# A change to a kernel

A Trainium2 kernel in raw Bass. Each change is traced through the code before it is run; then its result is given, and at the end why.

## The inputs

The reference program's inputs, by name, type and shape:

~~~text
x: float32 [16, 128, 128]
ctx_1024: float32 [16, 128, 128]
L0_xattn_Wq: float32 [128, 128]
L0_xattn_bq: float32 [128]
L0_xattn_Wk: float32 [128, 128]
L0_xattn_bk: float32 [128]
L0_xattn_Wv: float32 [128, 128]
L0_xattn_bv: float32 [128]
L0_xattn_Wo: float32 [128, 128]
L0_xattn_bo: float32 [128]
L0_ffn_Wr: float32 [128, 16]
L0_ffn_Wg: float32 [16, 128, 64]
L0_ffn_Wu: float32 [16, 128, 64]
L0_ffn_Wd: float32 [16, 64, 128]
L0_ffn_Sg: float32 [128, 128]
L0_ffn_Su: float32 [128, 128]
L0_ffn_Sd: float32 [128, 128]
~~~

## The kernel

This version passes the check below. Parts that the changes do not touch are left out, as marked.

~~~python
from contextlib import ExitStack
import numpy as np
import concourse.bass as bass
from concourse import mybir
F32 = mybir.dt.float32
F32R = mybir.dt.float32r
F16 = mybir.dt.float16
BF16 = mybir.dt.bfloat16
ALU = mybir.AluOpType
ACT = mybir.ActivationFunctionType
AX_X = mybir.AxisListType.X
P = 128
H, DH = 16, 8
HG = 4
NHG = H // HG
NB = 2
T = NB * P
E, FE = 16, 64
NCH = E * FE // P + 1
SHARED = NCH - 1
PAIRS = SHARED // 2
EPS = 1e-5
BIAS_A = 1000.0
BIAS_SCALE = 16384.0
SPLIT_SLOPES = 7
SMALL_SLOPES = 4
SROWS = 4 * DH
ZROWS = 96
AROWS = ZROWS + 2
def at_start(i):
    return isinstance(i, int) and i == 0
def slopes():
    hh = np.arange(1, H + 1, dtype=np.float32)
    return np.exp(-np.power(np.float32(5000.0), (hh - 1) / (H - 1) * np.float32(0.8))).astype(np.float32)
def constants():
    i = np.arange(P)
    dist = ((BIAS_A + np.abs(i[:, None] - i[None, :])) / BIAS_SCALE).astype(np.float16)
    return {"c_ident": np.eye(P, dtype=np.float32), "c_dist": dist}
def xattn_moe_kernel(nc, x, ctxT, wqkvoT, bqk, bv, bo, wgT, wuT, wd, wr, c_ident, c_dist, out):
    NG = x.shape[1] // NB
# ... lines 41 to 45 left out
    with stack:
        def sb(name, shape, dt=F32):
            return stack.enter_context(nc.sbuf_tensor(name, shape, dt))
        def psum(name, shape):
            return stack.enter_context(nc.psum_tensor(name, shape, F32))
        def sem(name):
            return stack.enter_context(nc.semaphore(name))
# ... lines 53 to 61 left out
        wr_hi, wr_lo = sb("wr_hi", [P, E], F32R), sb("wr_lo", [P, E], F32R)
        ident, ident16 = sb("ident", [P, P]), sb("ident16", [P, P], F16)
        dist16 = sb("dist16", [P, P], F16)
        slope_hi = sb("slope_hi", [P, SPLIT_SLOPES, P], F16)
        slope_lo = sb("slope_lo", [P, SPLIT_SLOPES, P], F16)
        slope_small = sb("slope_small", [P, SMALL_SLOPES, P], BF16)
        neg_half, eps_sb = sb("neg_half", [P, NB]), sb("eps_sb", [P, NB])
# ... lines 69 to 72 left out
        xn, xnT = sb("xn", [P, NB, P]), sb("xnT", [P, T])
        qk_parts = sb("qk_parts", [P, 4, 2, T], F16)
        stacks_sb = sb("stacks_sb", [AROWS, H, 2, T], F16)
        qs, ks = stacks_sb[:, :, 0], stacks_sb[:, :, 1]
        v_aug = sb("v_aug", [P, NB, 2, 4, 32])
        nmax = sb("nmax", [P, NB, H])
        nsplit = sb("nsplit", [P, NB, 2, H], F16)
        nmT = sb("nmT", [2 * H, NB, P], F16)
        probs = sb("probs", [P, NB, H * P])
        pv_sb = sb("pv_sb", [P, 4 * P])
        rden = sb("rden", [P, 4, 4])
        attn, attnT = sb("attn", [P, P]), sb("attnT", [P, P])
        xb = sb("xb", [P, NB, P])
        stats2, mv2 = sb("stats2", [P, NB, 6]), sb("mv2", [P, NB, 2])
        ve2, rstd2 = sb("ve2", [P, NB]), sb("rstd2", [P, NB])
        x2n = sb("x2n", [P, NB, P])
        x2_hi, x2_lo = sb("x2_hi", [P, T], F32R), sb("x2_lo", [P, T], F32R)
        lmax, lsh, le = sb("lmax", [P, NB]), sb("lsh", [P, NB, E]), sb("le", [P, NB, E])
        lsum, lrec = sb("lsum", [P, NB]), sb("lrec", [P, NB])
        pr = sb("pr", [P, NB, E + 8])
        top8, drop8 = sb("top8", [P, NB, 8]), sb("drop8", [P, NB, 8])
        rest = sb("rest", [P, NB, E + 8])
        cw = sb("cw", [P, NB, E])
        cwT = sb("cwT", [E, T])
        crep = sb("crep", [P, NCH - 1, T])
        th, tg = sb("th", [P, 2, T]), sb("tg", [P, 2, T])
        hid = sb("hid", [P, NCH, T])
        carrier, pool_carrier = sb("carrier", [P, 1]), sb("pool_carrier", [P, 2])
        cw_dram = nc.dram_tensor("cw_dram", [NG, E, T], F32, kind="Internal").ap()
        ps_s = [psum("ps_s0", [P, 512]), psum("ps_s1", [P, 512])]
        ps_st = [psum("ps_st0", [P, 512]), psum("ps_st1", [P, 512])]
        ps_pv = psum("ps_pv", [P, 512])
        ps_up = [psum("ps_up0", [P, 2, T]), psum("ps_up1", [P, 2, T])]
        ps_dn = psum("ps_dn", [P, T])
        ps_nm = ps_s[0][0:2 * H, 0:P // 2].bitcast(F16)
        ps_qk, ps_v = ps_st[1], ps_s[1][:, 0:T]
        ps_x2T, ps_lg, ps_cwT = ps_st[0][:, 0:T], ps_st[0][:, T:T + NB * E], ps_pv[0:E, 0:T]
        ps_xT = ps_s[0][:, T:2 * T]
        ps_aT, ps_o = ps_pv[:, 0:P], ps_pv[:, P:2 * P]
        s_x, s_wqkvo, s_small, s_const, s_wexp = (sem(n) for n in ("s_x", "s_wqkvo", "s_small", "s_const", "s_wexp"))
        s_ctx, s_stack, s_cwd, s_crep, s_out = (sem(n) for n in ("s_ctx", "s_stack", "s_cwd", "s_crep", "s_out"))
        s_nm = [sem("s_nm0"), sem("s_nm1")]
        pool_setup, dve_setup, act_setup = sem("pool_setup"), sem("dve_setup"), sem("act_setup")
        xT_mm, qk_mm, v_mm, s_mm, nm_mm, st_mm, pv_mm, pvT_mm, aT_mm, o_mm, x2T_mm, lg_mm, cwT_mm, up_mm, dn_mm = (
            sem(n) for n in ("xT_mm", "qk_mm", "v_mm", "s_mm", "nm_mm", "st_mm", "pv_mm", "pvT_mm", "aT_mm", "o_mm",
                             "x2T_mm", "lg_mm", "cwT_mm", "up_mm", "dn_mm"))
        xT_sb, qkhi_sb, nm_sb, exp_sb, pvev_sb, aT_sb, x2hi_sb, lexp_sb, cwT_sb, tanh_sb = (
            sem(n) for n in ("xT_sb", "qkhi_sb", "nm_sb", "exp_sb", "pvev_sb", "aT_sb", "x2hi_sb", "lexp_sb", "cwT_sb",
                             "tanh_sb"))
        st1_sb, mv1_sb, xn_sb, qklo_sb, v_sb, max_sb, nh_sb, ns_sb, rden_sb, attn_sb, x1_sb, st2_sb, mv2_sb, x2n_sb = (
            sem(n) for n in ("st1_sb", "mv1_sb", "xn_sb", "qklo_sb", "v_sb", "max_sb", "nh_sb", "ns_sb", "rden_sb",
                             "attn_sb", "x1_sb", "st2_sb", "mv2_sb", "x2n_sb"))
        x2lo_sb, lmax_sb, lsh_sb, route_sb, cw_sb, tg_sb, hid_sb, y_sb = (
            sem(n) for n in ("x2lo_sb", "lmax_sb", "lsh_sb", "route_sb", "cw_sb", "tg_sb", "hid_sb", "y_sb"))
        ve1_sb, rstd1_sb, xb_sb, ve2_sb, rstd2_sb, hc_sb, pairs_sb, ctx_sb = (
            sem(n) for n in ("ve1_sb", "rstd1_sb", "xb_sb", "ve2_sb", "rstd2_sb", "hc_sb", "pairs_sb", "ctx_sb"))
        own = sem("pool_own")
        stack_pads = sem("stack_pads")
        LATE_DOWN = 5
        ROUTE = 6
        def run_steps(eng, step):
            step(0, 1, 2, 3)
            with eng.Fori(1, NG - 3) as k:
                step(k, k + 1, k + 2, k + 3)
            step(NG - 3, NG - 2, NG - 1, None)
            step(NG - 2, NG - 1, None, None)
            step(NG - 1, None, None, None)
        block = stack.enter_context(nc.Block())
        @block.sync
        def _(sp):
            def stacks(p):
                if not at_start(p):
                    sp.wait_ge(st_mm, 2 * NHG * p)
                sp.wait_ge(pairs_sb, 3 * p + 3)
                if at_start(p):
                    sp.wait_ge(stack_pads, 3)
                for t in range(4):
                    sp.dma_start(stacks_sb[DH * t:DH * (t + 1)].rearrange("d h k t -> d h (k t)"),
                                 qk_parts[:, t].rearrange("p k t -> p (k t)")).then_inc(s_stack, 16)
            def shift_rows(a, b):
                sp.wait_ge(nm_sb, 2 * a + b + 1)
                sp.dma_start(qs[ZROWS:AROWS, :, b * P:(b + 1) * P], nmT[:, b, :]).then_inc(s_nm[b], 16)
            def spread_weights(f):
                if not at_start(f):
                    sp.wait_ge(hc_sb, PAIRS * f)
                sp.wait_ge(cwT_sb, f + 1)
                sp.dma_start(cw_dram[f], cwT[:]).then_inc(s_cwd, 16)
                sp.wait_ge(s_cwd, 16 * f + 16)
                for odd in range(2):
                    src = bass.AP(cw_dram.tensor, f * (E * T) + odd * T, [[0, FE], [2 * T, E // 2], [1, T]])
                    sp.dma_start(crep[FE * odd:FE * (odd + 1), :, :], src).then_inc(s_crep, 16)
            def store(f):
                sp.wait_ge(y_sb, f + 1)
                sp.dma_start(out[:, bass.ds(f * NB, NB), :], x1_all[:, bass.ds(f * NB, NB), :]).then_inc(s_out, 16)
            def step(f, a, p, q):
                if a is not None:
                    shift_rows(a, 0)
                if f is not None:
                    spread_weights(f)
                if a is not None:
                    shift_rows(a, 1)
                if f is not None and not at_start(f):
                    store(f - 1)
                if p is not None:
                    stacks(p)
            sp.dma_start(x_all[:, 0:NB, :], x[:, 0:NB, :]).then_inc(s_x, 16)
# ... lines 179 to 199 left out
        def _(pe):
            mm = nc.tensor.matmul
            def project_x(p):
                pe.wait_ge(xn_sb, p + 1)
                if at_start(p):
                    pe.wait_ge(s_const, 32)
                for b in range(NB):
                    last = nc.tensor.transpose(ps_xT[:, b * P:(b + 1) * P], xn[:, b, :], ident[:])
                last.then_inc(xT_mm, 1)
            def project_q(p):
                pe.wait_ge(xT_sb, p + 1)
                if at_start(p):
                    pe.wait_ge(dve_setup, 2)
                    pe.wait_ge(s_wqkvo, 32)
                mm(ps_qk[:, 0:T], wT[:, 0, :], xnT[:], start=True, stop=True)
            def project_k(p):
                if at_start(p):
                    pe.wait_ge(s_ctx, 16)
                elif isinstance(p, int) and p == 1:
                    pe.wait_ge(s_ctx, 32)
                mm(ps_qk[:, T:2 * T], wT[:, 1, :], ctx_all[:, bass.ds(p * T, T)], start=True, stop=True).then_inc(qk_mm, 1)
            def project_v(p):
                pe.wait_ge(ctx_sb, p + 1)
                if not at_start(p):
                    pe.wait_ge(max_sb, 2 * NHG * p)
                for b in range(NB):
                    last = mm(ps_v[:, b * P:(b + 1) * P], ctx_g[:, b * P:(b + 1) * P], wT[:, 2, :], start=True, stop=True)
                last.then_inc(v_mm, 1)
            def scores(a, b, g, p=None):
                bank, n = ps_s[g % 2], 2 * NHG * a + NHG * b + g
                if b == 0 and g == 0:
                    pe.wait_ge(s_stack, 64 * a + 64)
                    if p is not None:
                        pe.wait_ge(xT_sb, p + 1)
                    if at_start(a):
                        pe.wait_ge(own, 8)
                        pe.wait_ge(stack_pads, 3)
                elif b == 0 and g == 1:
                    pe.wait_ge(v_sb, a + 1)
                else:
                    pe.wait_ge(max_sb, n - 1)
                    if b == 1 and g == 0:
                        pe.wait_ge(nm_sb, 2 * a + 1)
                if g == 0:
                    mm(bank[:], dist16[:], slope_hi[:, 0:HG, :], start=True, stop=False, skip_group_check=True)
                for h in range(HG * g, HG * g + HG):
                    o = (h - HG * g) * P
                    last = mm(bank[:, o:o + P], qs[0:ZROWS, h, b * P:(b + 1) * P], ks[0:ZROWS, h, b * P:(b + 1) * P],
                              start=(g > 0), stop=True, skip_group_check=True)
                last.then_inc(s_mm, 1)
            def shift_T(a, b):
                pe.wait_ge(ns_sb, 2 * a + b + 1)
                nc.tensor.transpose(ps_nm, nsplit[:, b, :, :].rearrange("p s h -> p (s h)"), ident16[:]).then_inc(nm_mm, 1)
            def scores_T(a, b, g, f=None, p=None):
                bank = ps_st[g % 2]
                if f is not None:
                    pe.wait_ge(lsh_sb, f + 1)
                if p is not None:
                    pe.wait_ge(qklo_sb, 2 * p + 2)
                if at_start(a) and b == 0:
                    if g >= 2:
                        pe.wait_ge(exp_sb, g - 1)
                else:
                    pe.wait_ge(exp_sb, 2 * NHG * a + NHG * b + g - 1)
                if g == 0:
                    pe.wait_ge(s_nm[b], 16 * a + 16)
                h0, first = HG * g, True
                n_split = min(max(SPLIT_SLOPES - h0, 0), HG)
                n_small = min(max(SPLIT_SLOPES + SMALL_SLOPES - h0, 0), HG) - n_split
                if n_split:
                    for part in (slope_hi, slope_lo):
                        mm(bank[:, 0:n_split * P], dist16[:], part[:, h0:h0 + n_split, :], start=first, stop=False,
                           skip_group_check=True)
                        first = False
                if n_small:
                    j = h0 + n_split - SPLIT_SLOPES
                    mm(bank[:, n_split * P:(n_split + n_small) * P], dist16[:], slope_small[:, j:j + n_small, :],
                       start=first, stop=False, skip_group_check=True)
                    first = False
                for h in range(h0, h0 + HG):
                    o = (h - h0) * P
                    last = mm(bank[:, o:o + P], ks[:, h, b * P:(b + 1) * P], qs[:, h, b * P:(b + 1) * P],
                              start=first, stop=True, skip_group_check=True)
                    first = False
                last.then_inc(st_mm, 1)
            def weigh_values(a, b, f=None):
                pe.wait_ge(exp_sb, 2 * NHG * a + NHG * (b + 1))
                if b == 0:
                    pe.wait_ge(v_sb, a + 1)
                if f is not None:
                    pe.wait_ge(cwT_sb, f + 1)
                if not (at_start(a) and b == 0):
                    pe.wait_ge(x1_sb, 2 * a + b)
                for r in range(2):
                    n = (3, 1)[r]
                    for c in range(4):
                        h = 3 * c if r == 0 else 12 + c
                        last = mm(ps_pv[32 * c:32 * c + 32, r * 3 * P:(r * 3 + n) * P], v_aug[:, b, r, c, :],
                                  probs[:, b, h * P:(h + n) * P], start=True, stop=True, skip_group_check=True)
                last.then_inc(pv_mm, 1)
            def values_T(a, b):
                pe.wait_ge(pvev_sb, 2 * a + b + 1)
                for l in range(4):
                    last = nc.tensor.transpose(ps_pv[:, l * P:(l + 1) * P], pv_sb[:, l * P:(l + 1) * P], ident[:])
                last.then_inc(pvT_mm, 1)
            def attention_T(a, b):
                pe.wait_ge(attn_sb, 2 * a + b + 1)
                nc.tensor.transpose(ps_aT, attn[:], ident[:]).then_inc(aT_mm, 1)
            def project_out(a, b):
                pe.wait_ge(aT_sb, 2 * a + b + 1)
                mm(ps_o, attnT[:], wT[:, 3, :], start=True, stop=True).then_inc(o_mm, 1)
            def expert_in_T(f):
                pe.wait_ge(x2n_sb, NB * f + NB)
                for b in range(NB):
                    last = nc.tensor.transpose(ps_x2T[:, b * P:(b + 1) * P], x2n[:, b, :], ident[:])
                last.then_inc(x2T_mm, 1)
            def router(f):
                for b in range(NB):
                    for n, (u, w) in enumerate(((x2_lo, wr_hi), (x2_hi, wr_lo), (x2_hi, wr_hi))):
                        last = mm(ps_lg[:, b * E:(b + 1) * E], u[:, b * P:(b + 1) * P], w[:], start=(n == 0), stop=(n == 2))
                last.then_inc(lg_mm, 1)
            def weights_T(f):
                pe.wait_ge(cw_sb, f + 1)
                for b in range(NB):
                    last = nc.tensor.transpose(ps_cwT[:, b * P:(b + 1) * P], cw[:, b, :], ident[:])
                last.then_inc(cwT_mm, 1)
            def up(f, c):
                if c == 0:
                    pe.wait_ge(x2hi_sb, f + 1)
                    if at_start(f):
                        pe.wait_ge(act_setup, 3)
                        pe.wait_ge(dve_setup, 5)
                if not (at_start(f) and c < 2):
                    pe.wait_ge(hid_sb, NCH * f + max(c - 1, 0))
                gate_up = ((wg_hi, wg_lo), (wu_hi, wu_lo))
                for k, weights in enumerate(gate_up):
                    for n, w in enumerate(weights):
                        mm(ps_up[c % 2][:, k, :], w[:, c, :], x2_hi[:], start=(k == 0 and n == 0), stop=False,
                           skip_group_check=True)
                if c == 0:
                    pe.wait_ge(x2lo_sb, f + 1)
                for k, (hi, _) in enumerate(gate_up):
                    last = mm(ps_up[c % 2][:, k, :], hi[:, c, :], x2_lo[:], start=False, stop=True, skip_group_check=True)
                last.then_inc(up_mm, 1)
            def down(f, chunks):
                for c in chunks:
                    if c == 0:
                        if at_start(f):
                            pe.wait_ge(pool_setup, 1)
                        else:
                            pe.wait_ge(y_sb, f)
                    if c == SHARED:
                        pe.wait_ge(hid_sb, NCH * f + NCH)
                    elif c % 2 == 0:
                        pe.wait_ge(hc_sb, PAIRS * f + c // 2 + 1)
                    for b in range(NB):
                        last = mm(ps_dn[:, b * P:(b + 1) * P], hid[:, c, b * P:(b + 1) * P], wd_sb[:, c, :],
                                  start=(c == 0 and b == 0), stop=(c == SHARED), skip_group_check=True)
                    last.then_inc(dn_mm, 1)
            def step(f, a, p, q):
                fs, as_, ps, qs_ = f is not None, a is not None, p is not None, q is not None
                late = fs and not at_start(f)
                def late_down(*chunks):
                    if late: down(f - 1, chunks)
                if as_: scores(a, 0, 0, p)
                late_down(5)
                if as_: scores(a, 0, 1)
                if ps:
                    project_q(p)
                    project_k(p)
                if as_: scores(a, 0, 2)
                if fs: expert_in_T(f)
                if as_: scores(a, 0, 3)
                late_down(6)
                if fs:
                    up(f, 0)
                    up(f, 1)
                if as_: shift_T(a, 0)
                if fs: router(f)
                late_down(7)
                if fs:
                    up(f, 2)
                    up(f, 3)
                if as_:
                    scores_T(a, 0, 0, f=f)
                    scores(a, 1, 0)
                    scores_T(a, 0, 1, p=p)
                    scores(a, 1, 1)
                late_down(8)
                if fs: weights_T(f)
                if as_:
                    scores_T(a, 0, 2)
                    scores(a, 1, 2)
                if fs: up(f, 4)
                if as_:
                    scores_T(a, 0, 3)
                    scores(a, 1, 3)
                if as_: weigh_values(a, 0, f)
                if as_: shift_T(a, 1)
                if fs: up(f, 5)
                if as_: values_T(a, 0)
                if fs: up(f, 6)
                if ps: project_v(p)
                if as_:
                    attention_T(a, 0)
                    scores_T(a, 1, 0)
                    project_out(a, 0)
                    scores_T(a, 1, 1)
                if fs: up(f, 7)
                if as_: scores_T(a, 1, 2)
                if qs_: project_x(q)
                if as_: scores_T(a, 1, 3)
                if fs: down(f, (0, 1))
                if as_:
                    weigh_values(a, 1)
                if fs: down(f, (2,))
                if as_: values_T(a, 1)
                if fs: down(f, (3, 4))
                if as_: attention_T(a, 1)
                if fs: up(f, 8)
                if as_: project_out(a, 1)
            step(None, None, None, 0)
            step(None, None, 0, 1)
            step(None, 0, 1, 2)
            run_steps(pe, step)
            down(NG - 1, range(LATE_DOWN, NCH))
        @block.scalar
        def _(act):
            fn = nc.scalar.activation
            def x_T(p):
                act.wait_ge(xT_mm, p + 1)
                fn(xnT[:], ps_xT, ACT.Copy).then_inc(xT_sb, 1)
            def qk_high(p):
                act.wait_ge(qk_mm, p + 1)
                if at_start(p):
                    act.wait_ge(dve_setup, 2)
                else:
                    act.wait_ge(s_stack, 64 * p)
                for k in range(2):
                    fn(qk_parts[:, 0, k, :], ps_qk[:, k * T:(k + 1) * T], ACT.Identity, bias=bqk_sb[:, k:k + 1]).then_inc(qkhi_sb, 1)
            def shift_copy(a, b):
                act.wait_ge(nm_mm, 2 * a + b + 1)
                if not at_start(a):
                    act.wait_ge(s_nm[b], 16 * a)
                fn(nmT[:, b, :], ps_nm, ACT.Copy).then_inc(nm_sb, 1)
            def exponential(a, b, g):
                act.wait_ge(st_mm, 2 * NHG * a + NHG * b + g + 1)
                if g == 0 and not at_start(a):
                    act.wait_ge(pv_mm, 2 * a + b - 1)
                fn(probs[:, b, g * HG * P:(g + 1) * HG * P], ps_st[g % 2][:], ACT.Exp).then_inc(exp_sb, 1)
            def values_copy(a, b):
                act.wait_ge(pv_mm, 2 * a + b + 1)
                if not (at_start(a) and b == 0):
                    act.wait_ge(pvT_mm, 2 * a + b)
                fn(pv_sb[:], ps_pv[:], ACT.Copy).then_inc(pvev_sb, 1)
            def attention_copy(a, b):
                act.wait_ge(aT_mm, 2 * a + b + 1)
                if not (at_start(a) and b == 0):
                    act.wait_ge(o_mm, 2 * a + b)
                fn(attnT[:], ps_aT, ACT.Copy).then_inc(aT_sb, 1)
            def x2_high(f):
                act.wait_ge(x2T_mm, f + 1)
                if not at_start(f):
                    act.wait_ge(up_mm, NCH * f)
                fn(x2_hi[:], ps_x2T, ACT.Copy).then_inc(x2hi_sb, 1)
            def router_exp(f):
                act.wait_ge(lsh_sb, f + 1)
                if not at_start(f):
                    act.wait_ge(route_sb, ROUTE * f)
                fn(le[:], lsh[:], ACT.Exp).then_inc(lexp_sb, 1)
            def weights_copy(f):
                act.wait_ge(cwT_mm, f + 1)
                if not at_start(f):
                    act.wait_ge(s_cwd, 16 * f)
                fn(cwT[:], ps_cwT, ACT.Copy).then_inc(cwT_sb, 1)
            def tanh(f, c):
                act.wait_ge(up_mm, NCH * f + c + 1)
                if not (at_start(f) and c < 2):
                    act.wait_ge(tg_sb, NCH * f + max(c - 1, 0))
                fn(th[:, c % 2, :], ps_up[c % 2][:, 0, :], ACT.Tanh, scale=0.5).then_inc(tanh_sb, 1)
            def step(f, a, p, q):
                fs, as_, ps, qs_ = f is not None, a is not None, p is not None, q is not None
                if fs: x2_high(f)
                if ps: qk_high(p)
                if fs: tanh(f, 0)
                if as_: shift_copy(a, 0)
                if fs:
                    tanh(f, 1)
                    router_exp(f)
                    tanh(f, 2)
                if as_: exponential(a, 0, 0)
                if fs: tanh(f, 3)
                if as_: exponential(a, 0, 1)
                if fs: weights_copy(f)
                if as_: exponential(a, 0, 2)
                if fs: tanh(f, 4)
                if as_:
                    exponential(a, 0, 3)
                    shift_copy(a, 1)
                    values_copy(a, 0)
                if fs:
                    tanh(f, 5)
                    tanh(f, 6)
                if as_:
                    attention_copy(a, 0)
                    exponential(a, 1, 0)
                    exponential(a, 1, 1)
                if fs: tanh(f, 7)
                if as_: exponential(a, 1, 2)
                if qs_: x_T(q)
                if as_:
                    exponential(a, 1, 3)
                    values_copy(a, 1)
                    attention_copy(a, 1)
                if fs: tanh(f, 8)
            nc.scalar.preload_act_table(ACT.Exp)
            step(None, None, None, 0)
            step(None, None, 0, 1)
            act.wait_ge(s_wexp, 64)
            fn(wg_hi[:], wg_sb[:], ACT.Copy).then_inc(act_setup, 1)
            fn(wu_hi[:], wu_sb[:], ACT.Copy).then_inc(act_setup, 1)
            fn(wr_hi[:], wr_sb[:], ACT.Copy).then_inc(act_setup, 1)
            step(None, 0, 1, 2)
            run_steps(act, step)
        @block.vector
        def _(dve):
            v = nc.vector
            def carry_wait():
                v.memset(carrier[:], 0.0)
            def norm1_stats(p):
                if at_start(p):
                    dve.wait_ge(s_x, 16)
                elif isinstance(p, int) and p == 1:
                    dve.wait_ge(s_x, 32)
                for b in range(NB):
                    v.bn_stats(stats1[:, b, :], x_all[:, p * NB + b, :]).then_inc(st1_sb, 1)
            def norm1_mean(p):
                dve.wait_ge(st1_sb, NB * p + NB)
                if not at_start(p):
                    dve.wait_ge(ve1_sb, p)
                carry_wait()
                for b in range(NB):
                    v.bn_aggr(mv1[:, b, :], stats1[:, b, :]).then_inc(mv1_sb, 1)
            def norm1(p):
                dve.wait_ge(rstd1_sb, p + 1)
                dve.wait_ge(mv1_sb, NB * p + NB)
                if not at_start(p):
                    dve.wait_ge(xT_mm, p)
                for b in range(NB):
                    last = v.tensor_scalar(xn[:, b, :], x_all[:, p * NB + b, :], mv1[:, b, 0:1], rstd1[:, b:b + 1],
                                           ALU.subtract, ALU.mult)
                last.then_inc(xn_sb, 1)
            def qk_low(p, k):
                dve.wait_ge(qkhi_sb, 2 * p + 2)
                if not at_start(p):
                    dve.wait_ge(s_stack, 64 * p)
                v.scalar_tensor_tensor(out=qk_parts[:, 1, k, :], in0=ps_qk[:, k * T:(k + 1) * T], scalar=bqk_sb[:, k:k + 1],
                                       in1=qk_parts[:, 0, k, :], op0=ALU.add, op1=ALU.subtract).then_inc(qklo_sb, 1)
            def values(p):
                dve.wait_ge(v_mm, p + 1)
                if not at_start(p):
                    dve.wait_ge(pv_mm, 2 * p)
                for b in range(NB):
                    for r, (h0, n) in enumerate(((0, 3), (12, 1))):
                        w = n * DH
                        src = ps_v[:, b * P + h0 * DH:b * P + h0 * DH + 4 * w].rearrange("p (c w) -> p c w", c=4)
                        bias = bv_rep[:, h0 * DH:h0 * DH + 4 * w].rearrange("p (c w) -> p c w", c=4)
                        last = v.tensor_tensor(v_aug[:, b, r, :, 0:w], src, bias, ALU.add)
                last.then_inc(v_sb, 1)
            def row_max(a, b, g):
                dve.wait_ge(s_mm, 2 * NHG * a + NHG * b + g + 1)
                v.tensor_reduce(nmax[:, b, HG * g:HG * g + HG], ps_s[g % 2][:].rearrange("p (h j) -> p h j", h=HG), AX_X, ALU.max,
                                negate=True).then_inc(max_sb, 1)
            def max_high(a, b):
                dve.wait_ge(max_sb, 2 * NHG * a + NHG * (b + 1))
                v.tensor_copy(nsplit[:, b, 0, :], nmax[:, b, :]).then_inc(nh_sb, 1)
            def max_low(a, b):
                dve.wait_ge(nh_sb, 2 * a + b + 1)
                v.tensor_tensor(nsplit[:, b, 1, :], nmax[:, b, :], nsplit[:, b, 0, :], ALU.subtract).then_inc(ns_sb, 1)
            def row_sums(a, b):
                dve.wait_ge(pvT_mm, 2 * a + b + 1)
                row = ps_pv[:].ap[0]
                v.reciprocal(rden[:], bass.AP(ps_pv, 24, [list(row), [P, 4], [32, 4]])).then_inc(rden_sb, 1)
            def normalise(a, b):
                row = ps_pv[:].ap[0]
                dve.wait_ge(rden_sb, 2 * a + b + 1)
                if not (at_start(a) and b == 0):
                    dve.wait_ge(aT_mm, 2 * a + b)
                v.tensor_tensor(attn[:, 0:96].rearrange("p (c l d) -> p l c d", c=4, l=3),
                                bass.AP(ps_pv, 0, [list(row), [P + DH, 3], [32, 4], [1, DH]]),
                                rden[:, 0:3, :].unsqueeze(3).to_broadcast([P, 3, 4, DH]), ALU.mult)
                v.tensor_tensor(attn[:, 96:128].rearrange("p (c d) -> p c d", c=4),
                                bass.AP(ps_pv, 3 * P, [list(row), [32, 4], [1, DH]]),
                                rden[:, 3, :].unsqueeze(2).to_broadcast([P, 4, DH]), ALU.mult).then_inc(attn_sb, 1)
            def residual1(a, b):
                dve.wait_ge(o_mm, 2 * a + b + 1)
                dve.wait_ge(xb_sb, a + 1)
                v.tensor_tensor(x1_all[:, a * NB + b, :], ps_o, xb[:, b, :], ALU.add).then_inc(x1_sb, 1)
            def norm2_stats(a, b):
                dve.wait_ge(x1_sb, 2 * a + b + 1)
                carry_wait()
                v.bn_stats(stats2[:, b, :], x1_all[:, a * NB + b, :]).then_inc(st2_sb, 1)
            def norm2_mean(a, b):
                dve.wait_ge(st2_sb, 2 * a + b + 1)
                if not at_start(a):
                    dve.wait_ge(ve2_sb, 2 * a + b - 1)
                carry_wait()
                v.bn_aggr(mv2[:, b, :], stats2[:, b, :]).then_inc(mv2_sb, 1)
            def norm2(a, b):
                dve.wait_ge(rstd2_sb, 2 * a + b + 1)
                dve.wait_ge(mv2_sb, 2 * a + b + 1)
                if not at_start(a):
                    dve.wait_ge(x2T_mm, a)
                v.tensor_scalar(x2n[:, b, :], x1_all[:, a * NB + b, :], mv2[:, b, 0:1], rstd2[:, b:b + 1],
                                ALU.subtract, ALU.mult).then_inc(x2n_sb, 1)
            def x2_low(f):
                dve.wait_ge(x2hi_sb, f + 1)
                if not at_start(f):
                    dve.wait_ge(up_mm, NCH * f)
                v.tensor_tensor(x2_lo[:], ps_x2T, x2_hi[:].bitcast(F32), ALU.subtract).then_inc(x2lo_sb, 1)
            logits = ps_lg.rearrange("p (b e) -> p b e", b=NB)
            def router_max(f):
                dve.wait_ge(lg_mm, f + 1)
                v.tensor_reduce(lmax[:], logits, AX_X, ALU.max).then_inc(lmax_sb, 1)
            def router_shift(f):
                if not at_start(f):
                    dve.wait_ge(lexp_sb, f)
                dve.wait_ge(lmax_sb, f + 1)
                v.tensor_tensor(lsh[:], logits, lmax[:].unsqueeze(2).to_broadcast([P, NB, E]), ALU.subtract).then_inc(lsh_sb, 1)
            def route(f, i):
                if i == 0:
                    dve.wait_ge(lexp_sb, f + 1)
                else:
                    dve.wait_ge(route_sb, ROUTE * f + i)
                if i == 0:
                    last = v.tensor_reduce(lsum[:], le[:], AX_X, ALU.add)
                elif i == 1:
                    last = v.reciprocal(lrec[:], lsum[:])
                elif i == 2:
                    last = v.tensor_tensor(pr[:, :, 0:E], le[:], lrec[:].unsqueeze(2).to_broadcast([P, NB, E]), ALU.mult)
                elif i == 3:
                    carry_wait()
                    for b in range(NB):
                        last = v.max(top8[:, b, :], pr[:, b, 0:E])
                elif i == 4:
                    last = v.tensor_copy(drop8[:, :, 0:2], top8[:, :, 0:2])
                elif i == 5:
                    carry_wait()
                    for b in range(NB):
                        last = v.match_replace(rest[:, b, :], drop8[:, b, :], pr[:, b, :], 0.0)
                else:
                    if not at_start(f):
                        dve.wait_ge(cwT_mm, f)
                    v.tensor_tensor(cw[:], pr[:, :, 0:E], rest[:, :, 0:E], ALU.subtract).then_inc(cw_sb, 1)
                    return
                last.then_inc(route_sb, 1)
            def gate(f, c):
                dve.wait_ge(tanh_sb, NCH * f + c + 1)
                v.scalar_tensor_tensor(out=tg[:, c % 2, :], in0=th[:, c % 2, :], scalar=1.0, in1=ps_up[c % 2][:, 0, :],
                                       op0=ALU.add, op1=ALU.mult).then_inc(tg_sb, 1)
            def hidden(f, c):
                dve.wait_ge(tg_sb, NCH * f + c + 1)
                v.tensor_tensor(hid[:, c, :], tg[:, c % 2, :], ps_up[c % 2][:, 1, :], ALU.mult).then_inc(hid_sb, 1)
            def residual2(f):
                dve.wait_ge(dn_mm, NCH * f + NCH)
                x1 = x1_all[:, bass.ds(f * NB, NB), :]
                v.tensor_tensor(x1, ps_dn[:].rearrange("p (b d) -> p b d", b=NB), x1, ALU.add).then_inc(y_sb, 1)
            def step(f, a, p, q):
                fs, as_, ps, qs_ = f is not None, a is not None, p is not None, q is not None
                if as_: row_max(a, 0, 0)
                if fs: norm2(f, 1)
                if as_:
                    row_max(a, 0, 1)
                    row_max(a, 0, 2)
                if fs: x2_low(f)
                if as_:
                    row_max(a, 0, 3)
                    max_high(a, 0)
                    max_low(a, 0)
                if fs:
                    gate(f, 0)
                    hidden(f, 0)
                    gate(f, 1)
                    router_max(f)
                    hidden(f, 1)
                    router_shift(f)
                if ps: qk_low(p, 0)
                if fs: route(f, 0)
                if ps: qk_low(p, 1)
                if fs:
                    route(f, 1)
                    gate(f, 2)
                    route(f, 2)
                    hidden(f, 2)
                    route(f, 3)
                if as_: row_max(a, 1, 0)
                if fs: route(f, 4)
                if qs_: norm1_stats(q)
                if fs:
                    route(f, 5)
                    gate(f, 3)
                    route(f, 6)
                if as_: row_max(a, 1, 1)
                if fs: hidden(f, 3)
                if as_: row_max(a, 1, 2)
                if qs_: norm1_mean(q)
                if as_: row_max(a, 1, 3)
                if fs: gate(f, 4)
                if as_: max_high(a, 1)
                if fs: hidden(f, 4)
                if as_: max_low(a, 1)
                if fs:
                    if not at_start(f): residual2(f - 1)
                if qs_: norm1(q)
                if fs:
                    gate(f, 5)
                    hidden(f, 5)
                if as_:
                    row_sums(a, 0)
                    normalise(a, 0)
                if fs:
                    gate(f, 6)
                    hidden(f, 6)
                if as_: residual1(a, 0)
                if fs: gate(f, 7)
                if as_: norm2_stats(a, 0)
                if fs: hidden(f, 7)
                if as_:
                    norm2_mean(a, 0)
                    row_sums(a, 1)
                    norm2(a, 0)
                    normalise(a, 1)
                if ps: values(p)
                if as_:
                    residual1(a, 1)
                    norm2_stats(a, 1)
                if fs: gate(f, 8)
                if as_: norm2_mean(a, 1)
                if fs: hidden(f, 8)
            v.memset(stacks_sb[0:ZROWS, 0:H // 2].bitcast(F32), 0.0).then_inc(stack_pads, 1)
            v.memset(stacks_sb[0:ZROWS, H // 2:].bitcast(F32), 0.0).then_inc(stack_pads, 1)
            v.memset(ks[ZROWS:AROWS, :, :], 1.0).then_inc(stack_pads, 1)
            dve.wait_ge(s_wqkvo, 32)
            v.tensor_scalar(wT[:, 0, :], wT[:, 0, :], q_scale, None, ALU.mult).then_inc(dve_setup, 1)
            v.tensor_scalar(bqk_sb[:, 0:1], bqk_sb[:, 0:1], q_scale, None, ALU.mult).then_inc(dve_setup, 1)
            step(None, None, None, 0)
            step(None, None, 0, 1)
            dve.wait_ge(act_setup, 3)
            v.tensor_tensor(wg_lo[:], wg_sb[:], wg_hi[:].bitcast(F32), ALU.subtract).then_inc(dve_setup, 1)
            v.tensor_tensor(wu_lo[:], wu_sb[:], wu_hi[:].bitcast(F32), ALU.subtract).then_inc(dve_setup, 1)
            v.tensor_tensor(wr_lo[:], wr_sb[:], wr_hi[:].bitcast(F32), ALU.subtract).then_inc(dve_setup, 1)
            step(None, 0, 1, 2)
# ... lines 752 to 754 left out
        def _(pool):
            g = nc.gpsimd
            def carry_wait(place):
                g.tensor_tensor(pool_carrier[:, place:place + 1], neg_half[:, 0:1], neg_half[:, 0:1], ALU.add)
            def inverse_deviation1(q):
                pool.wait_ge(mv1_sb, NB * q + NB)
                g.tensor_tensor(ve1[:], mv1[:, :, 1], eps_sb[:], ALU.add).then_inc(ve1_sb, 1)
                pool.wait_ge(ve1_sb, q + 1)
                if not at_start(q):
                    pool.wait_ge(xn_sb, q)
                g.tensor_tensor(rstd1[:], ve1[:], neg_half[:], ALU.pow).then_inc(rstd1_sb, 1)
            def inverse_deviation2(a, b):
                pool.wait_ge(mv2_sb, 2 * a + b + 1)
                g.tensor_tensor(ve2[:, b:b + 1], mv2[:, b, 1:2], eps_sb[:, b:b + 1], ALU.add).then_inc(ve2_sb, 1)
                pool.wait_ge(ve2_sb, 2 * a + b + 1)
                if not at_start(a):
                    pool.wait_ge(x2n_sb, 2 * a + b - 1)
                g.tensor_tensor(rstd2[:, b:b + 1], ve2[:, b:b + 1], neg_half[:, b:b + 1], ALU.pow).then_inc(rstd2_sb, 1)
            def add_bo(a):
                if at_start(a):
                    pool.wait_ge(s_small, 32)
                    pool.wait_ge(s_x, 32)
                else:
                    pool.wait_ge(x1_sb, 2 * a)
                for b in range(NB):
                    last = g.tensor_tensor(xb[:, b, :], x_all[:, a * NB + b, :], bo_rep[:], ALU.add)
                last.then_inc(xb_sb, 1)
            def copy_ctx(p):
                if at_start(p):
                    pool.wait_ge(s_ctx, 16)
                else:
                    if isinstance(p, int) and p == 1:
                        pool.wait_ge(s_ctx, 32)
                    pool.wait_ge(v_mm, p)
                carry_wait(0)
                g.tensor_copy(ctx_g[:], ctx_all[:, bass.ds(p * T, T)]).then_inc(ctx_sb, 1)
            def pair_parts(p):
                pool.wait_ge(qkhi_sb, 2 * p + 2)
                pool.wait_ge(qklo_sb, 2 * p + 2)
                if not at_start(p):
                    pool.wait_ge(s_stack, 64 * p)
                carry_wait(1)
                g.tensor_copy(qk_parts[:, 2:4, 1, :], qk_parts[:, 0:2, 1, :]).then_inc(pairs_sb, 1)
                for i in range(2):
                    g.tensor_copy(qk_parts[:, 2 + i, 0, :], qk_parts[:, 1 - i, 0, :]).then_inc(pairs_sb, 1)
            def weigh_experts(f, pair):
                if pair == 0:
                    pool.wait_ge(s_crep, 32 * f + 32)
                pool.wait_ge(hid_sb, NCH * f + 2 * pair + 2)
                h2, c2 = hid[:, 2 * pair:2 * pair + 2, :], crep[:, 2 * pair:2 * pair + 2, :]
                g.tensor_tensor(h2, h2, c2, ALU.mult).then_inc(hc_sb, 1)
            def step(f, a, p, q):
                if f is not None and not at_start(f):
                    weigh_experts(f - 1, PAIRS - 1)
                if p is not None:
                    pair_parts(p)
                if q is not None:
                    inverse_deviation1(q)
                if a is not None:
                    add_bo(a)
                if p is not None:
                    copy_ctx(p)
                if f is not None:
                    for pair in range(PAIRS - 1):
                        weigh_experts(f, pair)
                if a is not None:
                    inverse_deviation2(a, 0)
                    inverse_deviation2(a, 1)
# ... lines 823 to 846 left out
def kernel(x, ctx_1024, L0_xattn_Wq, L0_xattn_bq, L0_xattn_Wk, L0_xattn_bk, L0_xattn_Wv, L0_xattn_bv, L0_xattn_Wo,
# ... lines 848 to 851 left out
    def rows(a):
        return np.ascontiguousarray(a)
    def by_dim(w):
        return np.asarray(w).reshape(H, DH, -1).transpose(2, 1, 0).reshape(P, P)
    x, ctx = np.asarray(x), np.asarray(ctx_1024)
    B = x.shape[0]
# ... lines 858 to 874 left out
    aps = {n: nc.dram_tensor(f"in_{n}", a.shape, mybir.dt.from_np(a.dtype), kind="ExternalInput").ap()
           for n, a in arrays.items()}
    out = nc.dram_tensor("out_y", (P, B, P), F32, kind="ExternalOutput").ap()
# ... lines 878 to 881 left out
~~~

## The check

Each version is built for the chip and then run in the instruction-level simulator with its race detector on. The run must end, and the outputs must be finite and agree with the reference within bounds. A version can fail by a data race, a semaphore race, a deadlock, NaN or inf, wrong values, a read of memory that it has not written, or a refusal by the build. The simulator fills memory that was never written with NaN and refuses most reads of bytes that still belong to an earlier tile.

## Change 1, to the kernel above

~~~diff
--- before.py
+++ after.py
@@ -104,7 +104,7 @@
         ps_pv = psum("ps_pv", [P, 512])
         ps_up = [psum("ps_up0", [P, 2, T]), psum("ps_up1", [P, 2, T])]
         ps_dn = psum("ps_dn", [P, T])
-        ps_nm = ps_s[0][0:2 * H, 0:P // 2].bitcast(F16)
+        ps_nm = ps_pv[0:2 * H, T:T + P // 2].bitcast(F16)
         ps_qk, ps_v = ps_st[1], ps_s[1][:, 0:T]
         ps_x2T, ps_lg, ps_cwT = ps_st[0][:, 0:T], ps_st[0][:, T:T + NB * E], ps_pv[0:E, 0:T]
         ps_xT = ps_s[0][:, T:2 * T]
@@ -128,7 +128,7 @@
             sem(n) for n in ("ve1_sb", "rstd1_sb", "xb_sb", "ve2_sb", "rstd2_sb", "hc_sb", "pairs_sb", "ctx_sb"))
         own = sem("pool_own")
         stack_pads = sem("stack_pads")
-        LATE_DOWN = 5
+        LATE_DOWN = 3
         ROUTE = 6
         def run_steps(eng, step):
             step(0, 1, 2, 3)
@@ -238,8 +238,6 @@
                     pe.wait_ge(v_sb, a + 1)
                 else:
                     pe.wait_ge(max_sb, n - 1)
-                    if b == 1 and g == 0:
-                        pe.wait_ge(nm_sb, 2 * a + 1)
                 if g == 0:
                     mm(bank[:], dist16[:], slope_hi[:, 0:HG, :], start=True, stop=False, skip_group_check=True)
                 for h in range(HG * g, HG * g + HG):
@@ -249,6 +247,8 @@
                 last.then_inc(s_mm, 1)
             def shift_T(a, b):
                 pe.wait_ge(ns_sb, 2 * a + b + 1)
+                if b == 1:
+                    pe.wait_ge(nm_sb, 2 * a + 1)
                 nc.tensor.transpose(ps_nm, nsplit[:, b, :, :].rearrange("p s h -> p (s h)"), ident16[:]).then_inc(nm_mm, 1)
             def scores_T(a, b, g, f=None, p=None):
                 bank = ps_st[g % 2]
@@ -286,6 +286,7 @@
                 pe.wait_ge(exp_sb, 2 * NHG * a + NHG * (b + 1))
                 if b == 0:
                     pe.wait_ge(v_sb, a + 1)
+                    pe.wait_ge(nm_sb, 2 * a + 2)
                 if f is not None:
                     pe.wait_ge(cwT_sb, f + 1)
                 if not (at_start(a) and b == 0):
@@ -362,59 +363,57 @@
                 def late_down(*chunks):
                     if late: down(f - 1, chunks)
                 if as_: scores(a, 0, 0, p)
-                late_down(5)
+                late_down(3)
                 if as_: scores(a, 0, 1)
                 if ps:
                     project_q(p)
                     project_k(p)
                 if as_: scores(a, 0, 2)
                 if fs: expert_in_T(f)
+                late_down(4)
                 if as_: scores(a, 0, 3)
+                if fs: up(f, 0)
+                if as_: scores(a, 1, 0)
+                if fs: up(f, 1)
+                late_down(5)
+                if as_:
+                    scores(a, 1, 1)
+                    shift_T(a, 0)
+                if fs: router(f)
+                if as_: scores(a, 1, 2)
+                if fs: up(f, 2)
                 late_down(6)
-                if fs:
-                    up(f, 0)
-                    up(f, 1)
-                if as_: shift_T(a, 0)
-                if fs: router(f)
+                if as_: scores(a, 1, 3)
+                if fs: up(f, 3)
                 late_down(7)
-                if fs:
-                    up(f, 2)
-                    up(f, 3)
                 if as_:
                     scores_T(a, 0, 0, f=f)
-                    scores(a, 1, 0)
+                    shift_T(a, 1)
                     scores_T(a, 0, 1, p=p)
-                    scores(a, 1, 1)
+                if fs: up(f, 4)
+                if as_: scores_T(a, 0, 2)
                 late_down(8)
                 if fs: weights_T(f)
-                if as_:
-                    scores_T(a, 0, 2)
-                    scores(a, 1, 2)
-                if fs: up(f, 4)
-                if as_:
-                    scores_T(a, 0, 3)
-                    scores(a, 1, 3)
-                if as_: weigh_values(a, 0, f)
-                if as_: shift_T(a, 1)
+                if as_: scores_T(a, 0, 3)
                 if fs: up(f, 5)
-                if as_: values_T(a, 0)
+                if as_:
+                    scores_T(a, 1, 0)
+                    weigh_values(a, 0, f)
+                    scores_T(a, 1, 1)
+                    values_T(a, 0)
+                    scores_T(a, 1, 2)
+                if ps: project_v(p)
+                if as_:
+                    scores_T(a, 1, 3)
+                    attention_T(a, 0)
                 if fs: up(f, 6)
-                if ps: project_v(p)
-                if as_:
-                    attention_T(a, 0)
-                    scores_T(a, 1, 0)
-                    project_out(a, 0)
-                    scores_T(a, 1, 1)
+                if as_: project_out(a, 0)
+                if qs_: project_x(q)
+                if fs: down(f, (0,))
+                if as_: weigh_values(a, 1)
                 if fs: up(f, 7)
-                if as_: scores_T(a, 1, 2)
-                if qs_: project_x(q)
-                if as_: scores_T(a, 1, 3)
-                if fs: down(f, (0, 1))
-                if as_:
-                    weigh_values(a, 1)
-                if fs: down(f, (2,))
                 if as_: values_T(a, 1)
-                if fs: down(f, (3, 4))
+                if fs: down(f, (1, 2))
                 if as_: attention_T(a, 1)
                 if fs: up(f, 8)
                 if as_: project_out(a, 1)
@@ -481,36 +480,35 @@
                 fs, as_, ps, qs_ = f is not None, a is not None, p is not None, q is not None
                 if fs: x2_high(f)
                 if ps: qk_high(p)
-                if fs: tanh(f, 0)
+                if fs:
+                    tanh(f, 0)
+                    tanh(f, 1)
                 if as_: shift_copy(a, 0)
                 if fs:
-                    tanh(f, 1)
                     router_exp(f)
                     tanh(f, 2)
-                if as_: exponential(a, 0, 0)
-                if fs: tanh(f, 3)
-                if as_: exponential(a, 0, 1)
+                    tanh(f, 3)
+                if as_:
+                    exponential(a, 0, 0)
+                    shift_copy(a, 1)
+                    exponential(a, 0, 1)
+                if fs: tanh(f, 4)
+                if as_: exponential(a, 0, 2)
                 if fs: weights_copy(f)
-                if as_: exponential(a, 0, 2)
-                if fs: tanh(f, 4)
-                if as_:
-                    exponential(a, 0, 3)
-                    shift_copy(a, 1)
+                if as_: exponential(a, 0, 3)
+                if fs: tanh(f, 5)
+                if as_:
+                    exponential(a, 1, 0)
                     values_copy(a, 0)
-                if fs:
-                    tanh(f, 5)
-                    tanh(f, 6)
-                if as_:
+                    exponential(a, 1, 1)
+                    exponential(a, 1, 2)
+                    exponential(a, 1, 3)
                     attention_copy(a, 0)
-                    exponential(a, 1, 0)
-                    exponential(a, 1, 1)
+                if fs: tanh(f, 6)
+                if qs_: x_T(q)
+                if as_: values_copy(a, 1)
                 if fs: tanh(f, 7)
-                if as_: exponential(a, 1, 2)
-                if qs_: x_T(q)
-                if as_:
-                    exponential(a, 1, 3)
-                    values_copy(a, 1)
-                    attention_copy(a, 1)
+                if as_: attention_copy(a, 1)
                 if fs: tanh(f, 8)
             nc.scalar.preload_act_table(ACT.Exp)
             step(None, None, None, 0)
@@ -675,53 +673,54 @@
                 if as_:
                     row_max(a, 0, 3)
                     max_high(a, 0)
-                    max_low(a, 0)
+                if fs: gate(f, 0)
+                if as_: max_low(a, 0)
+                if fs: hidden(f, 0)
+                if as_: row_max(a, 1, 0)
                 if fs:
-                    gate(f, 0)
-                    hidden(f, 0)
                     gate(f, 1)
+                if as_: row_max(a, 1, 1)
+                if fs:
+                    hidden(f, 1)
                     router_max(f)
-                    hidden(f, 1)
+                if as_: row_max(a, 1, 2)
+                if fs:
                     router_shift(f)
+                    gate(f, 2)
                 if ps: qk_low(p, 0)
+                if fs: hidden(f, 2)
+                if as_: row_max(a, 1, 3)
                 if fs: route(f, 0)
+                if as_: max_high(a, 1)
+                if fs: route(f, 1)
+                if as_: max_low(a, 1)
+                if fs: route(f, 2)
                 if ps: qk_low(p, 1)
                 if fs:
-                    route(f, 1)
-                    gate(f, 2)
-                    route(f, 2)
-                    hidden(f, 2)
                     route(f, 3)
-                if as_: row_max(a, 1, 0)
-                if fs: route(f, 4)
+                    gate(f, 3)
+                    route(f, 4)
+                    hidden(f, 3)
+                    route(f, 5)
                 if qs_: norm1_stats(q)
                 if fs:
-                    route(f, 5)
-                    gate(f, 3)
                     route(f, 6)
-                if as_: row_max(a, 1, 1)
-                if fs: hidden(f, 3)
-                if as_: row_max(a, 1, 2)
+                    gate(f, 4)
                 if qs_: norm1_mean(q)
-                if as_: row_max(a, 1, 3)
-                if fs: gate(f, 4)
-                if as_: max_high(a, 1)
-                if fs: hidden(f, 4)
-                if as_: max_low(a, 1)
                 if fs:
+                    hidden(f, 4)
                     if not at_start(f): residual2(f - 1)
+                    gate(f, 5)
                 if qs_: norm1(q)
-                if fs:
-                    gate(f, 5)
-                    hidden(f, 5)
+                if fs: hidden(f, 5)
                 if as_:
                     row_sums(a, 0)
                     normalise(a, 0)
+                if fs: gate(f, 6)
+                if as_: residual1(a, 0)
                 if fs:
-                    gate(f, 6)
                     hidden(f, 6)
-                if as_: residual1(a, 0)
-                if fs: gate(f, 7)
+                    gate(f, 7)
                 if as_: norm2_stats(a, 0)
                 if fs: hidden(f, 7)
                 if as_:
~~~

### Trace

1. Hunks in order.
- `ps_nm` moves from `ps_s[0]` to `ps_pv[0:32, 256:320]`, viewed as F16 [32, 128].
- `LATE_DOWN` goes from 5 to 3.
- `scores` loses the `nm_sb` wait for b=1, g=0. `shift_T` gains `nm_sb >= 2a+1` for b=1. `weigh_values` gains `nm_sb >= 2a+2` for b=0.
- The PE step is reordered: all `scores(a,1,*)` come early, both `shift_T` come before `weights_T`, and late downs become 3 to 8.
- The ACT step is reordered: `shift_copy(a,1)` follows `exponential(a,0,0)`, and tanh and attention copies move.
- The DVE step is reordered: `row_max(a,1,*)` and `max_high`/`max_low(a,1)` come early, among the gate and route steps.

2. Is the new `ps_nm` operand legal? 64 fp32 columns are 128 F16 elements starting at byte 1024 of the bank, with unit step and even length. The Trainium skill's PSUM page says a 2-byte transpose then lands each element at its own address. It clears the bits of bank × quadrant, but every `ps_pv` matmul has `start=True, stop=True`, so no open sum is lost. The operand is legal.

3. Who else uses quadrant 0 of `ps_pv`? `weigh_values`, `values_T`, `ps_aT`, `ps_o` at columns 128:256, and `ps_cwT` at partitions 0:16, columns 0:256, each with its readers. Each needs checking against `shift_T` and `shift_copy`.

4. Can `shift_T(a,0)` meet the previous group's `residual1(a-1,1)`, which reads `ps_o`? `norm2_stats(a-1,1)` waits `x1_sb >= 2a` on DVE before `max_low(a,0)`, which raises `ns_sb` to 2a+1, and `shift_T` waits for that. Earlier reads by `values_copy`, `normalise` and `attention_copy` are each awaited through `pvev_sb`, `attn_sb` and `aT_sb`. This side is ordered.

5. Can `shift_T(a,1)` overwrite `ps_nm` while `shift_copy(a,0)` reads? The new `pe.wait_ge(nm_sb, 2 * a + 1)` stands before it. Can `weigh_values(a,0)` overwrite it under `shift_copy(a,1)`? The new wait for 2a+2 orders it.

6. The old wait in `scores(a,1,0)` protected `ps_s[0]`. `ps_nm` no longer lies there, and `max_sb >= 8a+3` covers `row_max(a,0,2)`. `project_x` writes `ps_s[0]` columns 256:512 after `xn_sb`, and `norm1(q)` follows `row_max(a,1,2)` on DVE. Nothing is lost with the removal.

7. `weights_T(f)` now sits after `shift_T(a,1)`. In step (f=0, a=1) PE issues `shift_T(1,1)`, `scores_T(1,0,1)`, `up(0,4)`, `scores_T(1,0,2)`, `weights_T(0)`. ACT issues `exponential(1,0,0)`, `shift_copy(1,1)`, `exponential(1,0,1)`. Does PE know that `shift_copy(1,1)` has finished reading `ps_pv` before it writes `ps_cwT` there?
- `scores_T(1,0,2)` waits `exp_sb >= 8+2-1 = 9`, which is `exponential(1,0,0)`, the instruction before `shift_copy(1,1)`.
- `scores_T(1,0,1)` waits `exp_sb >= 8` and `qklo_sb`.
- `up(0,4)` waits `hid_sb >= 3`.
- `late_down(8)` waits on hidden results of f-1.
- `weights_T` waits `cw_sb >= f+1`, from `route(f,6)`.

8. Could `route(f,6)` imply `shift_copy(a,1)`? Before it DVE awaits `lexp_sb` and `tanh_sb` up to `tanh(f,3)`, both before `exponential(a,0,0)` on ACT. `max_low(a,1)` precedes `shift_T(a,1)`, hence precedes the copy. `gate(f,4)`, whose tanh follows the copy, comes after `route(f,6)`. No path exists.

9. The first wait that would cover the copy is in `scores_T(a,0,3)`, `exp_sb >= 8a+2`, after `weights_T`. The wait for `nm_sb >= 2a+2` is later still. The PE write to partitions 0:16, columns 0:256 and the ACT read of partitions 0:32, columns 256:320 share bank and quadrant and are unordered. The bytes are disjoint, but the PSUM page says disjoint columns of one bank × quadrant still collide. In the old order `ps_nm` lay in another bank, so `weights_T` had no such partner.

10. How close in time? `scores_T(a,0,2)` starts after `exponential(a,0,0)`, as the copy does, and puts several matmuls before `weights_T`. The copy is a 128-element ACT read, so actual overlap is unlikely; only the missing ordering is certain. It recurs in each step with both f and a, from f=0, a=1 to f=NG-2, a=NG-1.

11. Do the late downs keep `hid` safe? NCH=9. `hidden(f,3)` needs `up(f,3)`, issued after `late_down(3)` to `(6)`; `up(f,4)` follows 7, and `up(f,8)` follows 8. Matmuls complete in program order, so `up_mm` implies the old reads ended. Chunk 3 has no own wait, but chunk 2's `hc_sb >= 4f+2` was passed in the previous step. The tail `range(3, 9)` gives nine `dn_mm` increments per group.

12. Can the new order deadlock? `scores(a,1,2)` needs `row_max(a,1,0)`, which follows `hidden(f,0)`, and `up(f,0)` is earlier on PE. `row_max(a,1,2)` follows `router_max`, and `router` precedes `scores(a,1,2)`. `shift_T(a,1)` needs `max_low(a,1)`, after `route(f,1)`, whose exponential precedes `exponential(a,0,0)` on ACT. `residual2(f-1)` needs `down(f-1,8)`, issued after `up(f,4)`, and `down(f,0)` comes later.

13. Second half: `values_copy(a,0)` follows `exponential(a,1,0)`, matching `scores_T(a,1,0)` before `weigh_values(a,0)`. `attention_T(a,0)` precedes `up(f,6)`, and ACT and DVE agree: `gate(f,6)`, then `residual1(a,0)`, with `project_out(a,0)` after `up(f,6)`. SP's `spread_weights(f)` precedes `shift_rows(a,1)`; its `cwT_sb` comes from `weights_T`, ahead of `scores_T(a,1,0)`. No cycle appears.

14. `ps_st` reuse: `scores_T(a,1,0)` waits 8a+3 and `scores_T(a,1,1)` waits 8a+4, so each bank's earlier exponential is done. `probs[:,1]` is guarded by `pv_mm >= 2a`. These close.

15. Weighing: the one open place is `weights_T(f)` against `shift_copy(a,1)` in one bank and quadrant of `ps_pv`, with no ordering wait. The forecast is a bank conflict reported as a data race. The main doubt is that the bytes are disjoint and the likely timing keeps the two apart, so a byte-wise or time-based detector would let it pass.

Verdict before the run: it fails with a data race (chance of passing: 42 in 100).

### Result

The version failed with a data race.

~~~text
PsumBankConflict: PSUM bank conflict (core 0): PE WRITE(ps_pv) and the earlier Activation READ(ps_pv) both use PSUM bank 4, partitions 0-31, and nothing orders them: the earlier instruction is Activation instruction #35 and engine PE is only synchronized with Activation instructions through #34.
Prior Instruction I-1660 : ACT Activation wait:S[s_nm1]>=16 out=[dt.float16@nmT_set+128:[[256, 32], [1, 128]]] in=[dt.float16@ps_pv_set+512:[[1024, 32], [1, 128]], 0, 1, 0] func=ActivationFunctionType.Copy  update:S[nm_sb]++1
Current Instruction I-498 :  PE Matmult wait:S[cw_sb]>=1 out=[dt.float32@ps_pv_set:[[512, 16], [1, 128]]] in=[dt.float32@ident_set:[[128, 128], [1, 128]], dt.float32@cw_set:[[32, 128], [1, 16]]] start_tensor_calc=True stop_tensor_calc=True is_transpose=True tile_size=(128, 32) tile_position=(0, 0) 
~~~

## Trying a fix

Step 7 found this fault. Activation #35, I-1660 with `wait:S[s_nm1]>=16`, is `shift_copy(1,1)`; PE I-498, waiting `cw_sb` >= 1, is `weights_T(0)`. PE knows Activation only through #34. `weights_T` must await `nm_sb >= 2a+2` itself, whenever its step has an `a`.

~~~diff
--- before.py
+++ after.py
@@ -320,6 +320,8 @@
                         last = mm(ps_lg[:, b * E:(b + 1) * E], u[:, b * P:(b + 1) * P], w[:], start=(n == 0), stop=(n == 2))
                 last.then_inc(lg_mm, 1)
-            def weights_T(f):
+            def weights_T(f, a=None):
                 pe.wait_ge(cw_sb, f + 1)
+                if a is not None:
+                    pe.wait_ge(nm_sb, 2 * a + 2)
                 for b in range(NB):
                     last = nc.tensor.transpose(ps_cwT[:, b * P:(b + 1) * P], cw[:, b, :], ident[:])
@@ -394,5 +396,5 @@
                 if as_: scores_T(a, 0, 2)
                 late_down(8)
-                if fs: weights_T(f)
+                if fs: weights_T(f, a)
                 if as_: scores_T(a, 0, 3)
                 if fs: up(f, 5)
~~~

The added wait puts `shift_copy(a,1)` before the `ps_cwT` write. What that copy needs, such as `shift_T(a,1)`, `scores_T(a,0,0)` and the previous group's row shift, is all issued earlier, so no cycle arises. The next `nm_sb` increment depends on a later PE transpose. The wait in `weigh_values` stays. What remains is the risk of a second conflict elsewhere in the reordered step that this one hid, perhaps at a left-out line. Chance of passing: 88 in 100.

The patched version passed the check.

The pass confirms the missing order, under the simulator; the patched version was not run on a chip. The patch cures the fault and keeps every move of the change. It gives up only the freedom of `weights_T` to run ahead of `shift_copy(a, 1)`. "must await" is too strong: placing `weights_T` after `scores_T(a, 0, 3)`, which waits `exp_sb` >= 8a+2, would also order the copy.

## Why change 1 failed

What decides the case is a rule of bank × 32-partition quadrant, not of bytes, stated by the Trainium skill's PSUM page. In the original kernel `ps_nm` lay in `ps_s[0]`, another bank than `ps_cwT`, so these lines needed no order between them.

A chip would be harmed whenever the two overlap: the page measures TensorE write against ScalarE read, disjoint columns included, as an error, with mostly wrong data read. An overlap on a chip is not run.

The trace in hindsight. The forecast was right. Steps 7 to 9 decided it, and both runs agree with them.

Step 11: "The tail `range(3, 9)` gives nine" is false: the tail gives six increments, and `down(f, (0,))` with `down(f, (1, 2))` gives the other three.

Step 13: "its `cwT_sb` comes from `weights_T`" is false: `weights_T` raises `cwT_mm`; `weights_copy` raises `cwT_sb`, before `exponential(a, 0, 3)` on ACT, so the no-cycle finding stands, and the patched version ran to its end.

Step 10's "actual overlap is unlikely" is a guess about timing. Step 15's doubt is settled: the checker objects to unordered access of one bank and quadrant, though the bytes are disjoint.

To carry over. When a PSUM view moves into a bank that other stages use, list every access to that bank × quadrant in the new issue order. For each cross-engine pair, even where the columns are disjoint, count whether the later access is held by a semaphore value that the earlier access itself or a later compute instruction on its queue raises, directly or through a chain of waits on other engines.
